# A change to a kernel

A Trainium2 kernel in raw Bass. Each change is traced through the code before it is run; then its result is given, and at the end why.

## The inputs

From the reference program:

~~~python
kernel_name = 'mk_conv_attn_hybrid_d2_conv_nchw256_r2_1ec99b'
~~~

The reference program's inputs, by name, type and shape:

~~~text
x: float32 [32, 128, 32, 32]
L0_conv_Wq: float32 [128, 128]
L0_conv_bq: float32 [128]
L0_conv_Wk: float32 [128, 128]
L0_conv_bk: float32 [128]
L0_conv_Wv: float32 [128, 128]
L0_conv_bv: float32 [128]
L1_attn_in_proj_w: float32 [2, 512, 128]
L1_attn_conv_w: float32 [2, 256, 4]
L1_attn_conv_b: float32 [2, 256]
L1_attn_x_proj_w: float32 [2, 48, 256]
L1_attn_dt_proj_w: float32 [2, 256, 16]
L1_attn_dt_proj_b: float32 [2, 256]
L1_attn_A_log: float32 [2, 256, 16]
L1_attn_Dp: float32 [2, 256]
L1_attn_out_proj_w: float32 [2, 128, 256]
L1_attn_ln_g: float32 [128]
L1_attn_ln_b: float32 [128]
L1_attn_w1: float32 [256, 128]
L1_attn_b1: float32 [256]
L1_attn_w2: float32 [128, 256]
L1_attn_b2: float32 [128]
L1_ffn_attention_mask: float32 [8, 1, 1, 2048]
L1_ffn_wr: float32 [128, 1]
L1_ffn_br: float32 [1]
L1_ffn_w1: float32 [128, 512]
L1_ffn_b1: float32 [512]
L1_ffn_w2: float32 [512, 128]
L1_ffn_b2: float32 [128]
~~~

## The kernel

This version passes the check below. Parts that the changes do not touch are left out, as marked.

~~~python
import concourse.bass as bass
from concourse import mybir
from contextlib import ExitStack
import numpy as np
def conv_attn_mamba_mod_kernel(nc, I, out):
    fp32 = mybir.dt.float32
    bf16 = mybir.dt.bfloat16
    ALU = mybir.AluOpType
    ACT = mybir.ActivationFunctionType
    AX = mybir.AxisListType
    B, C, T = I["x"].shape
    P = 128
    NB = T // P
    BANK = 512
    NCH = T // BANK
    QB = BANK // P
    DIRS, DI, KCONV = I["conv_w"].shape
    NH = DI // P
    DS = I["A_log"].shape[2]
    DR = I["dt_proj_w"].shape[2]
    HM = I["w1"].shape[1] // P
    HF = I["f_w1"].shape[1] // P
    PAD = KCONV - 1
# ... lines 24 to 28 left out
    QUARTERS = DIRS * NCH
    ALL = QUARTERS * DS
    QUAD = 32
    XROWS = 2 * QUAD
    CAR = 4
    HCOLS = BANK + CAR * DS
# ... lines 35 to 108 stand in the diff
    with ctx:
        def sb(name, shape, dtype=fp32):
            return ctx.enter_context(nc.sbuf_tensor(name, shape, dtype))
# ... lines 112 to 118 left out
        ones_row = sb("ones_row", [1, P])
        wq = sb("wq", [C, C])
        wk = sb("wk", [C, C])
# ... lines 122 to 125 left out
        w_z = sb("w_z", [C, DIRS, DI])
        w_conv = sb("w_conv", [C, DIRS, KCONV, DI])
        conv_b = sb("conv_b", [P, DIRS, NH])
        w_rows = sb("w_rows", [P, DIRS, NH, XROWS])
# ... lines 130 to 136 left out
        w1 = sb("w1", [C, HM * P])
        b1 = sb("b1", [P, HM])
        w2 = sb("w2", [P, HM, C])
        b2_rows = sb("b2_rows", [P, C])
        wr = sb("wr", [C, 1])
        wr_cols = sb("wr_cols", [C, P])
        br = sb("br", [P, 1])
        f_w1 = sb("f_w1", [C, HF * P])
        f_b1 = sb("f_b1", [P, HF])
        f_w2 = sb("f_w2", [P, HF, C])
        f_b2 = sb("f_b2", [1, C])
        minus_half = sb("minus_half", [P, NB])
        x_in = sb("x_in", [C, T])
        q = sb("q", [C, T])
        k_all = sb("k_all", [C, T])
# ... lines 152 to 154 left out
        probs_t = sb("probs_t", [P, NB, P])
# ... lines 156 to 166 left out
        xc = sb("xc", [P, QUARTERS, NH, BANK])
# ... lines 168 to 184 left out
        hid = sb("hid", [P, HF, T])
# ... lines 186 to 190 left out
        def by_block(tile):
            return tile.rearrange("p (b c) -> p b c", c=C)
        m_normed, n2 = by_block(tile_a[:, :]), by_block(tile_a[:, :])
        n2c, out_s = tile_b[:, :], tile_b[:, :]
        h1 = hid[:, HM, :]
# ... lines 196 to 199 left out
        ps = ctx.enter_context(nc.psum_tensor("ps", [P, 8, BANK], fp32))
        def banks(n):
            return ps[:, n:n + 2, :].rearrange("p b c -> p (b c)")
        def blocks(n):
            return by_block(banks(n))
        def cols(c):
            return slice(c * BANK, (c + 1) * BANK)
# ... lines 207 to 264 left out
        q_made, k_made, v_made = sem("q_made"), sem("k_made"), sem("v_made")
        q_kept, k_kept, v_kept = sem("q_kept"), sem("k_kept"), sem("v_kept")
        scores_made, max_made, probs_made = sem("scores_made"), sem("max_made"), sem("probs_made")
        probs_turned, probs_kept = sem("probs_turned"), sem("probs_kept")
        attn_made, rinv_made, t1_made = sem("attn_made"), sem("rinv_made"), sem("t1_made")
# ... lines 270 to 277 left out
        xc_made, xc_kept = sem("xc_made"), sem("xc_kept")
        rows_made, rows_kept, c_stored = sem("rows_made"), sem("rows_kept"), sem("c_stored")
# ... lines 280 to 283 left out
        z_made, z_kept = sem("z_made"), sem("z_kept")
        y_turned, y_skip, y_gated = sem("y_turned"), sem("y_skip"), sem("y_gated")
        m_made, m_kept = sem("m_made"), sem("m_kept")
# ... lines 287 to 289 left out
        g_made, y_made, y_kept = sem("g_made"), sem("y_made"), sem("y_kept")
        mt_made, b2_added = sem("mt_made"), sem("b2_added")
        hid1_made, hid1_kept, hid1_leaky = sem("hid1_made"), sem("hid1_kept"), sem("hid1_leaky")
        mlp_made, t2_made, base_made = sem("mlp_made"), sem("t2_made"), sem("base_made")
        w_made, w_row_kept, w_turned, w_col_kept = (sem(n) for n in ("w_made", "w_row_kept", "w_turned", "w_col_kept"))
        counted, summed, w_kept_made = sem("counted"), sem("summed"), sem("w_kept_made")
        hid2_made, hid2_kept, ffn_made, t3_made = (sem(n) for n in ("hid2_made", "hid2_kept", "ffn_made", "t3_made"))
        out_turned, out_kept = sem("out_turned"), sem("out_kept")
        def split(n):
            k, s = divmod(n, DS)
            return k % QUARTERS // NCH, k % NCH, k % 2, s
# ... lines 301 to 308 stand in the diff
            def att(i):
                return Y if i % 2 and not now else X
            def prep(k, per, amount):
                return per * prepared.index(k) + amount
            def closing(k, per, amount):
                return per * closed.index(k) + amount
            def gates(k, per, amount):
                return per * k + amount
            after = ALL + LEAD if nxt else ALL
            with nc.Block() as block:
                @block.sync
                def _(sp):
                    def load_c(n):
                        k, s = divmod(n, DS)
                        if s == 0 and n:
                            sp.wait_ge(c_stored, prep(k - 1, 16, 16))
                        if now and (n >= RING or last and n == RING - 1):
# ... lines 326 to 347 stand in the diff
                        if step < end_step and step + RING < (ALL + AHEAD if nxt else ALL):
                            load_c(step + RING)
                    if nxt and not now:
                        for n in range(AHEAD):
                            load_c(ALL + n)
                    if now:
                        sp.wait_ge(t1_moved, 16)
                    for n in range(RING if now else AHEAD if nxt else 0):
                        sp.wait_ge(c_loaded[n], 16 * (1 if not now else ALL // RING - (n < AHEAD and not nxt)))
# ... lines 357 to 359 left out
                def _(pe):
                    def mm(o, a, b, first=True, last=True):
                        return nc.tensor.matmul(o, a, b, start=first, stop=last)
# ... lines 363 to 366 left out
                    def turn_ub(n, half):
                        if half == 0 and now:
                            if n >= LEAD:
                                pe.wait_ge(ub_made, n - LEAD + 1)
                                pe.wait_ge(ub_made_pool, n - LEAD + 1)
                        elif half == 0:
                            pe.wait_ge(ub_made, n - ALL + 1)
                            pe.wait_ge(ub_made_pool, n - ALL + 1)
                        if now:
                            pe.wait_ge(h_made, NH * (n - 1) + half + 1)
# ... lines 377 to 408 stand in the diff
                        return t
                    def turn_y(k):
                        pe.wait_ge(y_kept, k + left)
                        if k:
                            pe.wait_ge(u_kept, prep(k - 1, 1, 1))
                        for half in range(NH):
# ... lines 415 to 437 stand in the diff
                        for part in due(AT_CONV[k], at):
                            half, tap = divmod(part, KCONV)
                            if part == 0 and k == QUARTERS - 1:
                                pe.wait_ge(ln_kept[0], 1)
                            if tap == 0 and k in closed:
                                pe.wait_ge(y_skip, closing(k, NH, half + 1))
                                if k == 0 and half == 1:
                                    pe.wait_ge(m_kept, closing(0, 1, 1))
                            t = mm(ps[:, Y + half, :], w_conv[:, r, tap, half * P:(half + 1) * P], tokens(r, tap, c),
# ... lines 447 to 460 stand in the diff
                                pe.wait_ge(m_kept, closing(k, 1, 1))
                            elif k < QUARTERS - 1:
                                pe.wait_ge(z_kept, gates(k, NH, NH))
                            for b in range(QB):
                                t = nc.tensor.transpose(ps[:, Y + 1, b * QUAD:(b + 1) * QUAD],
                                                        rows[0:QUAD, b * P:(b + 1) * P], ident[0:QUAD, 0:QUAD])
                            t.then_inc(b_made, 1)
                        if at == AT_DT[k]:
                            pe.wait_ge(rows_kept, prep(k, 1, 1))
# ... lines 470 to 474 left out
                        if at == AT_UT[k]:
                            pe.wait_ge(u_made, prep(k, 1, 1))
# ... lines 477 to 481 left out
                    def finish_last(at):
                        if at == LN_TURN[1]:
                            pe.wait_ge(ln_made[1], NB)
# ... lines 485 to 539 stand in the diff
                            turn_blocks(res, X).then_inc(out_turned, 1)
                    def attend_next(at):
                        if at == AT_XT:
                            pe.wait_ge(x_loaded, 16)
# ... lines 544 to 582 stand in the diff
                                pe.wait_ge(z_kept, gates(QUARTERS - 1, NH, NH))
                            if last:
                                pe.wait_ge(t2_made, 1)
                            turn_blocks(x_tok, X).then_inc(ln_turned[0], 1)
                    def aside(at):
                        for k in closed:
                            close(at, k)
# ... lines 590 to 614 stand in the diff
                                turn_ub(ALL, half)
                @block.scalar
                def _(act):
                    other_tables = [True]
                    def exp_tables():
                        if other_tables[0]:
                            nc.scalar.preload_act_table_set("natural_log_exp_and_others")
                        other_tables[0] = False
                    def decay(n, half):
                        r, c, slot, s = split(n)
                        if s == 0 and n >= DS:
                            act.wait_ge(dt_kept, prep(n // DS - 1, NH, half + 1))
                        if now:
                            act.wait_ge(h_made, NH * (n - 2) + half + 1)
                        exp_tables()
                        act.activation(da[:, n % 2, half, :], dt[:, slot, half, :], ACT.Exp,
                                       scale=a_neg[:, r, half, s:s + 1]).then_inc(da_made, 1)
                    def scale_u(n):
                        r, c, slot, s = split(n)
# ... lines 634 to 651 left out
                    def prepare(at, k):
                        r, slot, side = (k + 1) % QUARTERS // NCH, (k + 1) % QUARTERS, (k + 1) % 2
                        if at == AT_XC[k]:
# ... lines 655 to 659 left out
                            for half in range(NH):
                                act.wait_ge(xc_made, prep(k, NH, half + 1))
                                act.activation(xc[:, slot, half, :], ps[:, Y + half, :], ACT.Silu,
                                               bias=conv_b[:, r, half:half + 1]).then_inc(xc_kept, 1)
                        if at == AT_ROWKEEP[k]:
                            act.wait_ge(rows_made, prep(k, 1, 1))
                            if k and now:
                                act.wait_ge(dt_made, prep(k - 1, NH, NH))
                                act.wait_ge(c_stored, prep(k - 1, 16, 16))
                            act.activation(rows[:], ps[0:XROWS, Y, :], ACT.Copy).then_inc(rows_kept, 1)
                        if at == AT_DTEXP[k]:
# ... lines 671 to 676 stand in the diff
                        normalize(at, 1)
                        if at == LN_KEEP[1]:
                            act.wait_ge(ln_turned[1], 1)
                            act.activation(h1, banks(X), ACT.Identity, bias=ln_b[:], scale=ln_g[:]
                                           ).then_inc(ln_kept[1], 1)
                        for o in due(AT_HID1, at):
                            act.wait_ge(hid1_made, o + 1)
# ... lines 684 to 703 left out
                    def attend_next(at):
# ... lines 705 to 707 left out
                        if at == AT_KKEEP:
                            act.wait_ge(k_made, 1)
                            act.activation(k_all[:], banks(X), ACT.Identity, bias=bk[:]).then_inc(k_kept, 1)
                        if at == AT_VKEEP:
                            act.wait_ge(v_made, 1)
                            act.activation(v_tok[:], blocks(X), ACT.Copy).then_inc(v_kept, 1)
                        for i in due(at_exp, at):
                            exp_tables()
                            act.wait_ge(max_made, i + 1)
                            if i:
# ... lines 718 to 723 stand in the diff
                            act.activation(x_pad[:, PAD:PAD + T], banks(X), ACT.Copy).then_inc(ln_kept[0], 1)
                    def aside(at):
                        for k in prepared:
                            prepare(at, k)
                        if now:
                            for k in due(AT_ZKEEP, at):
                                if k == QUARTERS - 1 or last and k % NCH == 1:
# ... lines 731 to 739 stand in the diff
                            attend_next(at)
                        if last:
                            finish_last(at)
# ... lines 743 to 755 stand in the diff
                                scale_u(ALL + n)
                                for half in range(NH):
                                    decay(ALL + n, half)
                @block.gpsimd
                def _(pool):
                    def scale_u(n):
                        r, c, slot, s = split(n)
                        if s == 0 and n >= DS:
                            pool.wait_ge(u_kept, prep(n // DS - 1, 1, 1))
                            pool.wait_ge(b_kept, prep(n // DS - 1, 1, 1))
# ... lines 766 to 771 left out
                    def times_c(n):
                        r, c, slot, s = split(n)
# ... lines 774 to 783 left out
                    def inverse_deviation(n):
                        pool.wait_ge(ln_var[n], NB)
# ... lines 786 to 790 left out
                        pool.tensor_tensor(rstd[:, n, :], var_eps[:, n, :], minus_half[:], ALU.pow).then_inc(ln_eps[n], 1)
                        pool.wait_ge(ln_eps[n], 3)
                        pool.tensor_tensor(shift[:, n, :], shift[:, n, :], rstd[:, n, :], ALU.mult).then_inc(ln_rstd[n], 1)
# ... lines 794 to 838 stand in the diff
                @block.vector
                def _(dve):
                    def scan(n, half):
                        r, c, slot, s = split(n)
                        at = 0 if c else CAR * (DS - s)
                        if n >= LEAD:
                            dve.wait_ge(da_made, NH * (n - LEAD) + half + 1)
# ... lines 846 to 930 left out
                    def finish_last(at):
# ... lines 932 to 967 left out
                            dve.scalar_tensor_tensor(w_kept[:], heavier[:, 2, :], float(KEPT), w_col[:], ALU.is_lt, ALU.mult
                                                     ).then_inc(w_kept_made, 1)
                        for part in due(AT_T3, at):
# ... lines 971 to 977 stand in the diff
                    def attend_next(at):
                        if at == AT_XTOK:
                            dve.wait_ge(xt_made, 1)
                            dve.tensor_tensor(x_tok[:], blocks(X), bv_rows[:].unsqueeze(1).to_broadcast([P, NB, C]),
                                              ALU.add).then_inc(xt_kept, 1)
                        for i in due(at_max, at):
# ... lines 984 to 994 stand in the diff
                                dve.wait_ge(xt_kept, 1)
                                if now:
                                    dve.wait_ge(t1_moved, 16)
                            dve.wait_ge(rinv_made, i + 1)
                            dve.wait_ge(attn_made, i + 1)
# ... lines 1000 to 1002 left out
                    def aside(at):
                        for k in closed:
                            close(at, k)
                        for k in prepared:
                            prepare(at, k)
                        if nxt:
                            attend_next(at)
                        if last:
                            finish_last(at)
                    for n in range(end_step):
# ... lines 1013 to 1025 stand in the diff
        turn(-1, last=False, now=False, nxt=True)
        turn(0, last=False, now=True, nxt=True)
        with nc.Fori(1, B - 1) as image:
            turn(image, last=True, now=True, nxt=True)
        turn(B - 1, last=True, now=True, nxt=False)
        turn(B, last=True, now=False, nxt=False)
def kernel(**inputs):
# ... lines 1033 to 1036 left out
    P = 128
# ... lines 1038 to 1040 left out
    B, C, H, W = x.shape
    m = {k.removeprefix("L1_attn_"): v for k, v in a.items() if k.startswith("L1_attn_")}
    f = {k.removeprefix("L1_ffn_"): v for k, v in a.items() if k.startswith("L1_ffn_")}
    DIRS, DI, KCONV = m["conv_w"].shape
# ... lines 1045 to 1077 left out
~~~

## The check

Each version is built for the chip and then run in the instruction-level simulator with its race detector on. The run must end, and the outputs must be finite and agree with the reference within bounds. A version can fail by a data race, a semaphore race, a deadlock, NaN or inf, wrong values, a read of memory that it has not written, or a refusal by the build. The simulator fills memory that was never written with NaN and refuses most reads of bytes that still belong to an earlier tile.

## Change 1, to the kernel above

~~~diff
--- before.py
+++ after.py
@@ -35,74 +35,83 @@
     LEAD = 2
     RING = 4
     AHEAD = 2
+    SLOTS = 4
     DB, YA, Y, X = 0, 2, 4, 6
-    def each(h):
-        return tuple(2 * DS * k + h for k in range(QUARTERS))
-    AT_YT = (1, 34, 66, 98)
-    AT_SKIP = (5, 37, 66, 99)
-    STEP_GATE = ((3, 3), (18, 19), (33, 34), (50, 50))
+    AT_YT = (2, 68, 132, 196)
+    AT_SKIP = (10, 74, 132, 198)
+    AT_GATE = ((12, 12), (72, 76), (132, 136), (200, 200))
     AT_CONV = (
-        (5, 5, 7, 7, 9, 12, 12, 13), (37, 38, 39, 39, 41, 42, 44, 47), (66, 68, 68, 68, 70, 71, 72, 74), (102, 103, 103, 104, 106, 107, 107, 109))
-    AT_XC = (15, 46, 74, 110)
-    AT_Z = (15, 47, 76, 77)
-    AT_ZKEEP = (15, 47, 77, 78)
-    AT_ROWS = (16, 49, 79, 112)
-    AT_ROWKEEP = (18, 50, 83, 112)
-    AT_M = (8, 50, 81, 114)
-    AT_MKEEP = (10, 51, 83, 116)
-    AT_B = (18, 51, 87, 114)
-    AT_BKEEP = (20, 53, 87, 116)
-    AT_DT = (21, 52, 87, 116)
-    AT_DTCUT = (23, 55, 88, 118)
-    AT_DTEXP = (22, 54, 89, 119)
-    AT_DTMAX = (25, 56, 90, 120)
-    AT_U = (27, 58, 90, 121)
-    AT_UT = (26, 57, 90, 121)
-    AT_UKEEP = (28, 59, 92, 123)
-    STEP_CSTORE = (9, 28, 42, 54)
-    AT_XT, AT_XTOK = 1, 3
-    AT_Q, AT_QKEEP = 3, 6
-    AT_K, AT_KKEEP = 6, 7
-    AT_V, AT_VKEEP = 11, 11
-    AT_S = (12, 17, 24, 29, 35, 41, 47, 53)
-    AT_MAX = (14, 19, 25, 31, 37, 43, 49, 55)
-    AT_EXP = (14, 19, 27, 31, 37, 42, 48, 55)
-    AT_PT = (14, 20, 25, 31, 38, 44, 50, 55)
-    AT_PTKEEP = (17, 22, 27, 33, 39, 46, 51, 57)
-    AT_PV = (16, 21, 27, 33, 40, 45, 51, 59)
-    AT_T1 = (17, 23, 29, 35, 41, 47, 54, 61)
-    FIRST_S = tuple(12 + 5 * i for i in range(8))
-    FIRST_MAX = tuple(13 + 5 * i for i in range(8))
-    FIRST_EXP = tuple(13 + 5 * i for i in range(8))
-    FIRST_PT = tuple(17 + 5 * i for i in range(8))
-    FIRST_PTKEEP = tuple(18 + 5 * i for i in range(8))
-    FIRST_PV = tuple(18 + 5 * i for i in range(8))
-    FIRST_T1 = tuple(19 + 5 * i for i in range(8))
-    LN_STATS = {0: (38, 62), 1: (2, 12), 2: (78, 81)}
-    LN_AGGR = {0: (40, 62), 1: (2, 14), 2: (80, 81)}
-    STEP_LN = {0: 32, 1: 11, 2: 41}
-    LN_APPLY = {0: (67, 69), 1: (27, 27), 2: (85, 85)}
-    LN_TURN = {0: 85, 1: 61, 2: 88}
-    LN_KEEP = {0: 86, 1: 65, 2: 89}
-    STEP_MT = (7, 7)
-    STEP_B2 = (8, 9)
-    STEP_T1OLD = 5
-    AT_W1 = (66, 70)
-    AT_HID1 = (67, 73)
-    AT_LEAKY = (72, 75)
-    AT_W2 = (75, 76)
-    AT_T2 = 77
-    STEP_BASE = (43, 45)
-    AT_W, AT_WKEEP = 90, 90
-    AT_WTURN, AT_WCOL = 98, 99
-    AT_RANK = (100, 104, 104, 106, 108, 112, 112, 116)
-    AT_WK = 116
-    AT_HID = (99, 102, 103, 106)
-    AT_GELU = (98, 103, 105, 109)
-    AT_FFN = (109, 111, 115, 115)
-    AT_T3 = (117, 117)
-    AT_OUT, AT_OUTKEEP = 118, 123
-    STEP_STORE = 61
+        (10, 10, 14, 14, 18, 24, 24, 26), (74, 76, 78, 78, 82, 84, 88, 94), (132, 136, 136, 136, 140, 142, 144, 148), (204, 206, 206, 208, 212, 214, 214, 218))
+    AT_XC = (30, 92, 148, 220)
+    AT_Z = ((30, 30), (94, 94), (152, 152), (154, 154))
+    AT_ZKEEP = (30, 94, 154, 156)
+    AT_ROWS = ((32, 32), (98, 98), (158, 158), (224, 224))
+    AT_ROWKEEP = (36, 100, 166, 224)
+    AT_M = ((16, 16), (100, 100), (162, 162), (228, 228))
+    AT_MKEEP = (20, 102, 166, 232)
+    AT_B = (36, 102, 174, 228)
+    AT_BKEEP = (40, 106, 174, 232)
+    AT_DT = (42, 104, 174, 232)
+    AT_DTCUT = (46, 110, 176, 236)
+    AT_DTEXP = (44, 108, 178, 238)
+    AT_DTLN = (44, 108, 178, 238)
+    AT_DTMAX = (50, 112, 180, 240)
+    AT_U = (54, 116, 180, 242)
+    AT_UT = (52, 114, 180, 242)
+    AT_UKEEP = (56, 118, 184, 246)
+    AT_CSTORE = (36, 112, 168, 216)
+    AT_XT = 2
+    AT_XTOK = 6
+    AT_Q = (6, 6)
+    AT_QKEEP = 12
+    AT_K = (12, 12)
+    AT_KKEEP = 14
+    AT_V = (22, 22)
+    AT_VKEEP = 22
+    AT_S = (24, 24, 34, 34, 48, 48, 58, 58, 70, 70, 82, 82, 94, 94, 106, 106)
+    AT_MAX = (28, 38, 50, 62, 74, 86, 98, 110)
+    AT_EXP = (28, 38, 54, 62, 74, 84, 96, 110)
+    AT_PT = (28, 40, 50, 62, 76, 88, 100, 110)
+    AT_PTKEEP = (34, 44, 54, 66, 78, 92, 102, 114)
+    AT_RINV = (34, 44, 54, 66, 78, 92, 102, 114)
+    AT_PV = (32, 32, 42, 42, 54, 54, 66, 66, 80, 80, 90, 90, 102, 102, 118, 118)
+    AT_T1 = (34, 46, 58, 70, 82, 94, 108, 122)
+    LN_STATS = {0: (76, 124), 1: (4, 24), 2: (156, 162)}
+    LN_AGGR = {0: (80, 124), 1: (4, 28), 2: (160, 162)}
+    LN_POW = {0: 128, 1: 44, 2: 164}
+    LN_APPLY = {0: (134, 138), 1: (54, 54), 2: (170, 170)}
+    LN_TURN = {0: 170, 1: 122, 2: 176}
+    LN_KEEP = {0: 172, 1: 130, 2: 178}
+    AT_MT = (28, 28)
+    AT_B2 = (32, 36)
+    AT_T1OLD = 20
+    AT_W1 = (132, 132, 140, 140)
+    AT_HID1 = (134, 146)
+    AT_LEAKY = (144, 150)
+    AT_W2 = (150, 150, 152, 152)
+    AT_T2 = 154
+    AT_BASE = (172, 180)
+    AT_W = (180, 180)
+    AT_WKEEP = 180
+    AT_WTURN = 196
+    AT_WCOL = 198
+    AT_RANK = (200, 208, 208, 212, 216, 224, 224, 232)
+    AT_WK = 232
+    AT_HID = (198, 198, 204, 204, 206, 206, 212, 212)
+    AT_GELU = (196, 206, 210, 218)
+    AT_FFN = (218, 218, 222, 222, 230, 230, 230, 230)
+    AT_T3 = (234, 234)
+    AT_OUT = 236
+    AT_OUTKEEP = 246
+    AT_STORE = 244
+    FIRST = SLOTS * 12
+    FIRST_S = tuple(FIRST + 4 * i for i in range(8) for c in range(2))
+    FIRST_MAX = tuple(FIRST + 1 + 4 * i for i in range(8))
+    FIRST_EXP = tuple(FIRST + 1 + 4 * i for i in range(8))
+    FIRST_PT = tuple(FIRST + 4 + 4 * i for i in range(8))
+    FIRST_PTKEEP = tuple(FIRST + 5 + 4 * i for i in range(8))
+    FIRST_PV = tuple(FIRST + 5 + 4 * i for i in range(8) for c in range(2))
+    FIRST_T1 = tuple(FIRST + 6 + 4 * i for i in range(8))
     def due(slots, g):
         return [part for part, at in enumerate(slots) if at == g]
     ctx = ExitStack()
@@ -301,8 +310,8 @@
         def turn(image, last, now, nxt):
             prepared = [k for k in range(QUARTERS) if (now if k < QUARTERS - 1 else nxt)]
             at_s, at_max, at_exp = (AT_S, AT_MAX, AT_EXP) if now else (FIRST_S, FIRST_MAX, FIRST_EXP)
-            at_pt, at_ptkeep, at_pv, at_t1 = ((AT_PT, AT_PTKEEP, AT_PV, AT_T1) if now else
-                                              (FIRST_PT, FIRST_PTKEEP, FIRST_PV, FIRST_T1))
+            at_pt, at_ptkeep, at_rinv, at_pv, at_t1 = ((AT_PT, AT_PTKEEP, AT_RINV, AT_PV, AT_T1) if now else
+                                                       (FIRST_PT, FIRST_PTKEEP, FIRST_PTKEEP, FIRST_PV, FIRST_T1))
             closed = [k for k in range(QUARTERS) if (now if k else last)]
             end_step = ALL if now else 0
             left = 1 if last else 0
@@ -326,22 +335,23 @@
                             sp.wait_ge(g_made, n - RING + 1 + left)
                         sp.dma_start(c_all[:, n % RING, :], c_rows[k % QUARTERS, s:s + 1, :].to_broadcast([P, BANK])
                                      ).then_inc(c_loaded[n % RING], 16)
-                    def aside(step):
-                        for k in due(STEP_CSTORE, step):
+                    def aside(at):
+                        for k in due(AT_CSTORE, at):
                             if k in prepared:
                                 sp.wait_ge(rows_kept, prep(k, 1, 1))
                                 sp.dma_start(c_rows[(k + 1) % QUARTERS], rows[QUAD + DR:XROWS, :]).then_inc(c_stored, 16)
-                        if step == STEP_T1OLD and now:
+                        if at == AT_T1OLD and now:
                             if last:
                                 sp.wait_ge(mt_made, 2)
                             sp.dma_start(t1_old[:], t1[:]).then_inc(t1_moved, 16)
-                        if step == STEP_STORE and last:
+                        if at == AT_STORE and last:
                             sp.wait_ge(out_kept, 1)
                             sp.dma_start(out[image - 1], out_s).then_inc(stored, 16)
                     if nxt:
                         sp.dma_start(x_in[:], I["x"][image + 1]).then_inc(x_loaded, 16)
                     for step in range(ALL):
-                        aside(step)
+                        for part in range(SLOTS):
+                            aside(SLOTS * step + part)
                         if step == 0 and now:
                             for n in range(AHEAD, RING):
                                 load_c(n)
@@ -377,32 +387,32 @@
                         for b in range(QB):
                             t = flip(ps[:, DB + half, b * P:(b + 1) * P], ub[:, n % 2, b, half * P:(half + 1) * P])
                         t.then_inc(dbx_made, 1)
-                    def add_y(n):
+                    def add_y(n, part):
                         k, s = divmod(n, DS)
-                        pe.wait_ge(g_made, n + 1 + left)
-                        if s == 0 and k + left:
-                            pe.wait_ge(y_kept, k + left)
-                        for b in range(QB):
+                        if part == 0:
+                            pe.wait_ge(g_made, n + 1 + left)
+                            if s == 0 and k + left:
+                                pe.wait_ge(y_kept, k + left)
+                        for b in (2 * part, 2 * part + 1):
                             for half in range(NH):
                                 t = add_flip(banks(YA)[:, b * DI + half * P:b * DI + (half + 1) * P],
                                              g[:, n % 2, half, b * P:(b + 1) * P],
                                              s == 0 and b % 2 == 0 and half == 0,
                                              s == DS - 1 and b % 2 == 1 and half == NH - 1)
-                        t.then_inc(y_made, 1)
+                        if part:
+                            t.then_inc(y_made, 1)
                     def tokens(r, tap, c):
                         if r == 0:
                             return x_pad[:, tap + c * BANK:tap + (c + 1) * BANK]
                         at = T + 2 * PAD - 1 - tap - c * BANK
                         return x_pad[:, at:at - BANK:-1]
-                    def gate(k):
+                    def gate(k, half):
                         r, c = divmod(k, NCH)
-                        for half in range(NH):
-                            if k < QUARTERS - 1:
-                                pe.wait_ge(xc_kept, prep(k, NH, half + 1))
-                            else:
-                                pe.wait_ge(z_kept, gates(k - 1, NH, half + 1))
-                            t = mm(ps[:, Y + half, :], w_z[:, r, half * P:(half + 1) * P], tokens(r, PAD, c))
-                        t.then_inc(z_made, 1)
+                        if k < QUARTERS - 1:
+                            pe.wait_ge(xc_kept, prep(k, NH, half + 1))
+                        else:
+                            pe.wait_ge(z_kept, gates(k - 1, NH, half + 1))
+                        mm(ps[:, Y + half, :], w_z[:, r, half * P:(half + 1) * P], tokens(r, PAD, c)).then_inc(z_made, 1)
                     def turn_blocks(src, bank):
                         for i in range(NB):
                             t = flip(banks(bank)[:, i * P:(i + 1) * P], src[:, i, :])
@@ -415,23 +425,25 @@
                             for b in range(QB):
                                 t = flip(ps[:, Y + half, b * P:(b + 1) * P], y_tok[:, b, half * P:(half + 1) * P])
                         t.then_inc(y_turned, 1)
-                    def project(k):
+                    def project(k, part):
                         r, slot = (k - 1) % QUARTERS // NCH, (k - 1) % QUARTERS
-                        pe.wait_ge(y_gated, closing(k, NH, NH))
-                        if k == QUARTERS - 1 and k in prepared:
-                            pe.wait_ge(xc_kept, prep(k, NH, NH))
-                        elif k and k in prepared:
-                            pe.wait_ge(z_kept, gates(k if k < QUARTERS - 2 else k + 1, NH, NH))
-                        for b in range(QB):
+                        if part == 0:
+                            pe.wait_ge(y_gated, closing(k, NH, NH))
+                            if k == QUARTERS - 1 and k in prepared:
+                                pe.wait_ge(xc_kept, prep(k, NH, NH))
+                            elif k and k in prepared:
+                                pe.wait_ge(z_kept, gates(k if k < QUARTERS - 2 else k + 1, NH, NH))
+                        for b in (2 * part, 2 * part + 1):
                             for half in range(NH):
                                 t = mm(ps[:, Y + 1, b * C:(b + 1) * C], xc[:, slot, half, b * P:(b + 1) * P],
                                        w_out[:, r, half, :], half == 0, half == NH - 1)
-                        t.then_inc(m_made, 1)
+                        if part:
+                            t.then_inc(m_made, 1)
                     def close(at, k):
                         if at == AT_YT[k]:
                             turn_y(k)
-                        if at == AT_M[k]:
-                            project(k)
+                        for part in due(AT_M[k], at):
+                            project(k, part)
                     def prepare(at, k):
                         r, c = divmod((k + 1) % QUARTERS, NCH)
                         slot = (k + 1) % QUARTERS
@@ -447,14 +459,14 @@
                                    tap == 0, tap == KCONV - 1)
                             if tap == KCONV - 1:
                                 t.then_inc(xc_made, 1)
-                        if at == AT_ROWS[k]:
-                            pe.wait_ge(xc_kept, prep(k, NH, NH))
-                            if k < QUARTERS - 1:
-                                pe.wait_ge(z_kept, gates(k if k < QUARTERS - 2 else k + 1, NH, 1))
-                            for half in range(NH):
-                                t = mm(ps[0:XROWS, Y, :], w_rows[:, r, half, :], xc[:, slot, half, :],
-                                       half == 0, half == NH - 1)
-                            t.then_inc(rows_made, 1)
+                        for half in due(AT_ROWS[k], at):
+                            if half == 0:
+                                pe.wait_ge(xc_kept, prep(k, NH, NH))
+                                if k < QUARTERS - 1:
+                                    pe.wait_ge(z_kept, gates(k if k < QUARTERS - 2 else k + 1, NH, 1))
+                            t = mm(ps[0:XROWS, Y, :], w_rows[:, r, half, :], xc[:, slot, half, :], half == 0, half == NH - 1)
+                            if half == NH - 1:
+                                t.then_inc(rows_made, 1)
                         if at == AT_B[k]:
                             pe.wait_ge(rows_kept, prep(k, 1, 1))
                             if k and k in closed:
@@ -485,55 +497,57 @@
                             if nxt:
                                 pe.wait_ge(t1_made, NB)
                             turn_blocks(m_normed, X).then_inc(ln_turned[1], 1)
-                        for o in due(AT_W1, at):
-                            if o == 0:
+                        for part in due(AT_W1, at):
+                            o, c = divmod(part, NCH)
+                            if part == 0:
                                 pe.wait_ge(ln_kept[1], 1)
-                            else:
+                            elif c == 0:
                                 pe.wait_ge(hid1_kept, o)
-                            for c in range(NCH):
-                                t = mm(ps[:, X + c, :], w1[:, o * P:(o + 1) * P], h1[:, cols(c)])
-                            t.then_inc(hid1_made, 1)
+                            t = mm(ps[:, X + c, :], w1[:, o * P:(o + 1) * P], h1[:, cols(c)])
+                            if c == NCH - 1:
+                                t.then_inc(hid1_made, 1)
                         for part in due(AT_W2, at):
-                            pe.wait_ge(hid1_leaky, HM)
-                            for b in range(QB):
-                                i = QB * part + b
+                            if part == 0:
+                                pe.wait_ge(hid1_leaky, HM)
+                            for i in (2 * part, 2 * part + 1):
                                 for o in range(HM):
-                                    t = mm(ps[:, X + part, b * C:(b + 1) * C], hid[:, o, i * P:(i + 1) * P], w2[:, o, :],
+                                    t = mm(banks(X)[:, i * C:(i + 1) * C], hid[:, o, i * P:(i + 1) * P], w2[:, o, :],
                                            o == 0, o == HM - 1)
-                            t.then_inc(mlp_made, 1)
+                            if part % 2:
+                                t.then_inc(mlp_made, 1)
                         if at == LN_TURN[2]:
                             pe.wait_ge(ln_made[2], NB)
                             pe.wait_ge(ln_kept[0] if nxt else t2_made, 1)
                             turn_blocks(n2, X).then_inc(ln_turned[2], 1)
-                        if at == AT_W:
+                        for c in due(AT_W, at):
                             pe.wait_ge(ln_kept[2], 1)
-                            for c in range(NCH):
-                                t = mm(ps[:, X + c, :], wr_cols[:], n2c[:, cols(c)])
-                            t.then_inc(w_made, 1)
+                            t = mm(ps[:, X + c, :], wr_cols[:], n2c[:, cols(c)])
+                            if c == NCH - 1:
+                                t.then_inc(w_made, 1)
                         if at == AT_WTURN:
                             pe.wait_ge(w_row_kept, 1)
                             for i in range(NB):
                                 t = nc.tensor.transpose(ps[:, X, i:i + 1], w_row[0:1, i * P:(i + 1) * P],
                                                         ident[0:1, 0:1])
                             t.then_inc(w_turned, 1)
-                        for o in due(AT_HID, at):
-                            if o == 0:
+                        for part in due(AT_HID, at):
+                            o, c = divmod(part, NCH)
+                            if part == 0:
                                 pe.wait_ge(w_col_kept, 1)
-                            else:
+                            elif c == 0:
                                 pe.wait_ge(hid2_kept, o)
-                            for c in range(NCH):
-                                t = mm(ps[:, X + c, :], f_w1[:, o * P:(o + 1) * P], n2c[:, cols(c)])
-                            t.then_inc(hid2_made, 1)
-                        for pair in due(AT_FFN, at):
-                            if pair == 0:
+                            t = mm(ps[:, X + c, :], f_w1[:, o * P:(o + 1) * P], n2c[:, cols(c)])
+                            if c == NCH - 1:
+                                t.then_inc(hid2_made, 1)
+                        for i in due(AT_FFN, at):
+                            if i == 0:
                                 pe.wait_ge(hid2_kept, HF)
-                            if pair % 2 == 0:
-                                mm(by_block(ps[:, X + pair // 2, :]), ones_row[:],
+                            if i % QB == 0:
+                                mm(by_block(ps[:, X + i // QB, :]), ones_row[:],
                                    f_b2[:].unsqueeze(1).to_broadcast([1, QB, C]), True, False)
-                            for i in (2 * pair, 2 * pair + 1):
-                                for o in range(HF):
-                                    t = mm(banks(X)[:, i * C:(i + 1) * C], hid[:, o, i * P:(i + 1) * P], f_w2[:, o, :],
-                                           False, i % QB == QB - 1 and o == HF - 1)
+                            for o in range(HF):
+                                t = mm(banks(X)[:, i * C:(i + 1) * C], hid[:, o, i * P:(i + 1) * P], f_w2[:, o, :],
+                                       False, i % QB == QB - 1 and o == HF - 1)
                             t.then_inc(ffn_made, 1)
                         if at == AT_OUT:
                             pe.wait_ge(t3_made, NB)
@@ -544,39 +558,44 @@
                             for i in range(NB):
                                 t = flip(banks(X)[:, i * C:(i + 1) * C], x_in[:, i * P:(i + 1) * P])
                             t.then_inc(xt_made, 1)
-                        if at == AT_Q:
+                        for c in due(AT_Q, at):
                             pe.wait_ge(xt_kept, 1)
-                            for c in range(NCH):
-                                t = mm(ps[:, X + c, :], wq[:], x_in[:, cols(c)])
-                            t.then_inc(q_made, 1)
-                        if at == AT_K:
+                            t = mm(ps[:, X + c, :], wq[:], x_in[:, cols(c)])
+                            if c == NCH - 1:
+                                t.then_inc(q_made, 1)
+                        for c in due(AT_K, at):
                             pe.wait_ge(q_kept, 1)
-                            for c in range(NCH):
-                                t = mm(ps[:, X + c, :], wk[:], x_in[:, cols(c)])
-                            t.then_inc(k_made, 1)
-                        if at == AT_V:
+                            t = mm(ps[:, X + c, :], wk[:], x_in[:, cols(c)])
+                            if c == NCH - 1:
+                                t.then_inc(k_made, 1)
+                        for c in due(AT_V, at):
                             pe.wait_ge(k_kept, 1)
-                            for i in range(NB):
+                            for i in range(QB * c, QB * (c + 1)):
                                 t = mm(banks(X)[:, i * C:(i + 1) * C], x_in[:, i * P:(i + 1) * P], wv[:])
-                            t.then_inc(v_made, 1)
-                        for i in due(at_s, at):
-                            if i == 0:
+                            if c == NCH - 1:
+                                t.then_inc(v_made, 1)
+                        for part in due(at_s, at):
+                            i, c = divmod(part, NCH)
+                            if part == 0:
                                 pe.wait_ge(v_kept, 1)
-                            elif now or i > 1:
+                            elif c == 0 and (now or i > 1):
                                 pe.wait_ge(t1_made, i if now else i - 1)
-                            for c in range(NCH):
-                                t = mm(ps[:, att(i) + c, :], q[:, i * P:(i + 1) * P], k_all[:, cols(c)])
-                            t.then_inc(scores_made, 1)
+                            t = mm(ps[:, att(i) + c, :], q[:, i * P:(i + 1) * P], k_all[:, cols(c)])
+                            if c == NCH - 1:
+                                t.then_inc(scores_made, 1)
                         for i in due(at_pt, at):
                             pe.wait_ge(probs_made, i + 1)
                             for b in range(NB):
                                 t = flip(banks(att(i))[:, b * P:(b + 1) * P], probs[:, b * P:(b + 1) * P])
                             t.then_inc(probs_turned, 1)
-                        for i in due(at_pv, at):
-                            pe.wait_ge(probs_kept, i + 1)
-                            for b in range(NB):
+                        for part in due(at_pv, at):
+                            i, c = divmod(part, NCH)
+                            if c == 0:
+                                pe.wait_ge(probs_kept, i + 1)
+                            for b in range(QB * c, QB * (c + 1)):
                                 t = mm(ps[:, att(i), 0:C], probs_t[:, b, :], v_tok[:, b, :], b == 0, b == NB - 1)
-                            t.then_inc(attn_made, 1)
+                            if c == NCH - 1:
+                                t.then_inc(attn_made, 1)
                         if at == LN_TURN[0]:
                             pe.wait_ge(ln_made[0], NB)
                             if now:
@@ -590,25 +609,31 @@
                         for k in prepared:
                             prepare(at, k)
                         if now:
-                            for k in due(AT_Z, at):
-                                gate(k)
+                            for k in range(QUARTERS):
+                                for half in due(AT_Z[k], at):
+                                    gate(k, half)
                         if nxt:
                             attend_next(at)
                         if last:
                             finish_last(at)
                     if last and not now:
-                        add_y(-1)
+                        for part in range(2):
+                            add_y(-1, part)
                     for n in range(end_step):
                         if n + 1 < ALL or nxt:
                             turn_ub(n + 1, 0)
-                        aside(2 * n)
+                        aside(SLOTS * n)
                         if n + 1 < ALL or nxt:
                             turn_ub(n + 1, 1)
+                        aside(SLOTS * n + 1)
                         if n or last:
-                            add_y(n - 1)
-                        aside(2 * n + 1)
+                            add_y(n - 1, 0)
+                        aside(SLOTS * n + 2)
+                        if n or last:
+                            add_y(n - 1, 1)
+                        aside(SLOTS * n + 3)
                     if not now:
-                        for at in range(2 * ALL):
+                        for at in range(SLOTS * ALL):
                             aside(at)
                         if nxt:
                             for half in range(NH):
@@ -671,6 +696,8 @@
                             exp_tables()
                             act.wait_ge(dt_cut, prep(k, NH, NH))
                             act.activation(dt[:, side, :, :], dt[:, side, :, :], ACT.Exp).then_inc(dt_exp, 1)
+                        if at == AT_DTLN[k]:
+                            exp_tables()
                             act.wait_ge(dt_exp, prep(k, 1, 1))
                             act.activation(dt[:, side, :, :], dt[:, side, :, :], ACT.Ln, bias=1.0).then_inc(dt_log, 1)
                     def finish_last(at):
@@ -718,6 +745,11 @@
                                 act.wait_ge(probs_turned, i)
                             act.activation(probs[:], banks(att(i)), ACT.Exp, bias=nmax[:, i:i + 1],
                                            accum_out=rowsum[:, i:i + 1]).then_inc(probs_made, 1)
+                        for i in due(at_ptkeep, at):
+                            act.wait_ge(probs_turned, i + 1)
+                            if i:
+                                act.wait_ge(attn_made, i)
+                            act.activation(probs_t[:], blocks(att(i)), ACT.Copy).then_inc(probs_kept, 1)
                         normalize(at, 0)
                         if at == LN_KEEP[0]:
                             act.wait_ge(ln_turned[0], 1)
@@ -731,9 +763,9 @@
                                     act.wait_ge(y_gated, closing((k - 1) % QUARTERS, NH, NH))
                                 if k == QUARTERS - 2:
                                     act.wait_ge(y_gated, closing(k - 1, NH, NH))
-                                act.wait_ge(z_made, gates(k, 1, 1))
                                 other_tables[0] = True
                                 for half in range(NH):
+                                    act.wait_ge(z_made, gates(k, NH, half + 1))
                                     act.activation(sz[:, k % NCH, half, :], ps[:, Y + half, :], ACT.Silu
                                                    ).then_inc(z_kept, 1)
                         if nxt:
@@ -743,13 +775,16 @@
                     for n in range(end_step):
                         if n + LEAD < after:
                             scale_u(n + LEAD)
-                        aside(2 * n)
-                        aside(2 * n + 1)
+                        aside(SLOTS * n)
+                        aside(SLOTS * n + 1)
                         if n + LEAD < after:
-                            for half in range(NH):
-                                decay(n + LEAD, half)
+                            decay(n + LEAD, 0)
+                        aside(SLOTS * n + 2)
+                        if n + LEAD < after:
+                            decay(n + LEAD, 1)
+                        aside(SLOTS * n + 3)
                     if not now:
-                        for at in range(2 * ALL):
+                        for at in range(SLOTS * ALL):
                             aside(at)
                         if nxt:
                             for n in range(LEAD):
@@ -794,45 +829,48 @@
                     def half_sum(o, a, b, part):
                         some = slice(QB * part, QB * (part + 1))
                         return pool.tensor_tensor(o[:, some, :], a[:, some, :], b[:, some, :], ALU.add)
-                    def aside(step):
+                    def aside(at):
                         for k in closed:
                             slot = (k - 1) % QUARTERS
-                            for half in due(STEP_GATE[k], step):
+                            for half in due(AT_GATE[k], at):
                                 pool.wait_ge(y_skip, closing(k, NH, half + 1))
                                 if k:
                                     pool.wait_ge(z_kept, gates(k - 1, NH, half + 1))
                                 pool.tensor_tensor(xc[:, slot, half, :], xc[:, slot, half, :], sz[:, slot % NCH, half, :],
                                                    ALU.mult).then_inc(y_gated, 1)
                         if last:
-                            for part in due(STEP_MT, step):
+                            for part in due(AT_MT, at):
                                 if part == 0:
                                     pool.wait_ge(m_kept, closing(0, 1, 1))
                                 half_sum(res, m_sum, t1_old, part).then_inc(mt_made, 1)
-                            for part in due(STEP_B2, step):
+                            for part in due(AT_B2, at):
                                 pool.wait_ge(mt_made, part + 1)
                                 some = slice(QB * part, QB * (part + 1))
                                 pool.tensor_tensor(res[:, some, :], res[:, some, :],
                                                    b2_rows[:].unsqueeze(1).to_broadcast([P, QB, C]), ALU.add
                                                    ).then_inc(b2_added, 1)
                             for n in (1, 2):
-                                if step == STEP_LN[n]:
+                                if at == LN_POW[n]:
                                     inverse_deviation(n)
-                            for part in due(STEP_BASE, step):
+                            for part in due(AT_BASE, at):
                                 pool.wait_ge(ln_made[2], NB)
                                 half_sum(res, res, n2, part).then_inc(base_made, 1)
-                        if nxt and step == STEP_LN[0]:
+                        if nxt and at == LN_POW[0]:
                             inverse_deviation(0)
                     if last:
                         times_c(-1)
                     for n in range(end_step):
                         if n + LEAD < after:
                             scale_u(n + LEAD)
-                        aside(n)
+                        aside(SLOTS * n)
+                        aside(SLOTS * n + 1)
                         if n < ALL - 1:
                             times_c(n)
+                        aside(SLOTS * n + 2)
+                        aside(SLOTS * n + 3)
                     if not now:
-                        for step in range(ALL):
-                            aside(step)
+                        for at in range(SLOTS * ALL):
+                            aside(at)
                         if nxt:
                             for n in range(LEAD):
                                 scale_u(ALL + n)
@@ -971,7 +1009,7 @@
                             if part == 0:
                                 dve.wait_ge(w_kept_made, 1)
                             dve.wait_ge(base_made, part + 1)
-                            dve.wait_ge(ffn_made, 2 * (part + 1))
+                            dve.wait_ge(ffn_made, QB * (part + 1))
                             for i in range(QB * part, QB * (part + 1)):
                                 dve.scalar_tensor_tensor(res[:, i, :], blocks(X)[:, i, :], w_kept[:, i:i + 1],
                                                          res[:, i, :], ALU.mult, ALU.add).then_inc(t3_made, 1)
@@ -984,11 +1022,8 @@
                             dve.wait_ge(scores_made, i + 1)
                             dve.tensor_reduce(nmax[:, i:i + 1], banks(att(i)), AX.X, ALU.max, negate=True
                                               ).then_inc(max_made, 1)
-                        for i in due(at_ptkeep, at):
-                            dve.wait_ge(probs_turned, i + 1)
-                            if i:
-                                dve.wait_ge(attn_made, i)
-                            dve.tensor_copy(probs_t[:], blocks(att(i))).then_inc(probs_kept, 1)
+                        for i in due(at_rinv, at):
+                            dve.wait_ge(probs_made, i + 1)
                             dve.reciprocal(rinv[:, i:i + 1], rowsum[:, i:i + 1]).then_inc(rinv_made, 1)
                         for i in due(at_t1, at):
                             if i == 0:
@@ -1013,13 +1048,15 @@
                         scan(n, 0)
                         if n % DS == 1 and (n > DS or last):
                             keep_y(n // DS - 1)
-                        aside(2 * n)
+                        aside(SLOTS * n)
+                        aside(SLOTS * n + 1)
                         scan(n, 1)
-                        aside(2 * n + 1)
+                        aside(SLOTS * n + 2)
+                        aside(SLOTS * n + 3)
                     if last and not now:
                         keep_y(-1)
                     if not now:
-                        for at in range(2 * ALL):
+                        for at in range(SLOTS * ALL):
                             aside(at)
             nums = [s.num for s in turn_sems]
             nc.all_engine_barrier(sems_to_clear=range(min(nums), max(nums) + 1))
~~~

### Trace

**Step 1. The hunks in order.**
- Tables: `SLOTS = 4` is new. PE, ACT and DVE times are doubled, Pool and SP step times are multiplied by 4. `AT_DTLN`, `AT_RINV` and new `FIRST_*` tables appear. Several PE tables become nested or doubled.
- `turn`: `at_rinv` is selected.
- SP: `aside` runs four times per step for `c_rows`, `t1_old`, `out`.
- PE: `add_y`, `project`, `gate`, `w_rows`, W1, W2, W, HID, FFN, Q, K, V, S and PV are cut into parts. This touches banks YA, Y, X and semaphores `y_made`, `m_made`, `z_made`, `ffn_made` and others.
- PE main loop: `add_y(n - 1, 0)` and `add_y(n - 1, 1)` now surround `aside(SLOTS * n + 2)`.
- ACT: the Ln has its own slot, the `probs_t` copy arrives, `z_made` is waited per half, and decays sit between asides.
- Pool: four asides surround `times_c(n)`.
- DVE: T3 waits `QB * (part + 1)`, the `probs_t` copy leaves, the reciprocal waits on `probs_made`, and there are four asides per step.

**Step 2. Are the tables a faithful rescale?** The largest slot is 246, old 123, so `2 * ALL` and `4 * ALL` fit ALL = 64, DS = 16, QUARTERS = 4. Samples: `AT_YT` 1, 34, 66, 98 gives 2, 68, 132, 196. `AT_CONV[3]` 102..109 gives 204..218. `STEP_GATE` (18, 19) gives (72, 76). `STEP_CSTORE` 54 gives 216. `LN_TURN` 85, 61, 88 gives 170, 122, 176. The values used with `now` are all even, so only slots 4n and 4n+2 carry work there. `FIRST_*` has odd slots, but it is used only without `now`, where the asides run in one plain sequence.

**Step 3. Do the counts of the split groups hold?** `z_made` now rises once per half. ACT waits `gates(k, NH, half + 1)`, so for k = 0 the waits are 1 and 2, and for k = 3 they are 7 and 8. `ffn_made` rises once per block, 8 in all, and T3 waits 4 and 8. W2 has parts 0..3 with increments at parts 1 and 3, so `mlp_made` still reaches 2. `hid1_made` and `hid2_made` rise only at c = 1, once per o. The counts agree.

**Step 4. Does the cutting change accumulation groups?** `project(k, 0)` covers b 0, 1 and part 1 covers b 2, 3. Each region runs start to stop with half 0 then half 1, inside one call. PV for one i spans two parts, start at b == 0 and stop at b == 7, both parts at the same slot with only their own matmuls between. In `add_y`, start is given at b 0 and b 2, half 0. With DI = 256 these fall at columns 0 and 512, the two YA banks, so each bank gets its own start. No start clears an open group.

**Step 5. Is the moved `probs_t` copy ordered?** ACT waits `probs_turned` i + 1 and `attn_made` i, then reads `blocks(att(i))` and writes `probs_t`. PE waits `probs_kept` i + 1 before PV. DVE's reciprocal reads `rowsum` after `probs_made` i + 1, which is attached to the exp that writes it. At slot 54 ACT does exp 2, then the copy of block 2. PE transposes block 2 at slot 50, waiting for `probs_made` 3. ACT reaches 54 after `decay(15, 0)`, which needs `scan(13, 0)`. That scan's PE producer `turn_ub(13, 0)` was issued before slot 48, so this wait resolves. A ScalarE PSUM read to SBUF is legal.

**Step 6. Does the DVE and PE interleave survive?** DVE at 4n lies after `scan(n, 0)`, and PE at 4n follows `turn_ub(n + 1, 0)`, which waits for that scan. DVE at 4n+2 follows `scan(n, 1)`, and so does PE's. A slot 4n+1 would be dangerous: PE's lies behind `turn_ub(n + 1, 1)`, hence behind `scan(n, 1)`, while DVE's lies before that scan. With `now` no odd slot is filled.

**Step 7. What moved relative to `y_made`?** Formerly PE ran all of `add_y(n - 1)` and then `aside(2 * n + 1)`. Now it runs `add_y(n - 1, 0)`, `aside(4n + 2)`, `add_y(n - 1, 1)`, and the increment is under `if part:`. So work at slot 4n+2 comes before the increment for step n-1. Does anything at such a slot need it?

Middle quarter, k = 1: `turn_y(1)` is at 68, n = 17. The quarter's last `add_y(15, 1)` ran in trip n = 16. DVE's `keep_y(0)` follows `scan(17, 0)`, which directly from PE needs only `turn_ub(17, 0)`. This resolves. Quarters 2 and 3, at 132 (n = 33) and 196 (n = 49), behave the same.

Carried quarter, k = 0, in a turn with `last` and `now`: `AT_YT[0]` = 2, so n = 0 and the slot is 4·0+2. PE's trip 0 is:
1. `turn_ub(1, 0)`, `aside(0)`, `turn_ub(1, 1)`, `aside(1)`.
2. `add_y(-1, 0)`: waits `g_made` 1 and issues blocks b 0, 1, with no increment.
3. `aside(2)`: `closed` includes 0 because `last`. `turn_y(0)` executes `pe.wait_ge(y_kept, k + left)`, that is `y_kept` ≥ 1.
4. `add_y(-1, 1)`: blocks b 2, 3, then the first `y_made` increment.

**Step 8. Who raises `y_kept` to 1?** DVE calls `keep_y(n // DS - 1)` at n = 1 when `last`, which is `keep_y(-1)`, the first of the turn. Its body is left out. Its role follows from printed lines: `add_y(0, 0)` waits `y_kept` ≥ 1 before reusing YA, and `turn_y` reads `y_tok` after it. It therefore copies the finished carried sums out of YA, and needs `add_y(-1)` complete, signalled by `y_made` 1. That increment is item 4, behind the wait of item 3 on PE's own queue. The Trainium skill's TensorE page says only LDWEIGHTS is pulled ahead, while matmuls stay in program order, so item 4 cannot pass item 3.

Could an older count satisfy the wait? The turn ends with `nc.all_engine_barrier(sems_to_clear=...)` over the turn semaphores, and the waits use `left` as a per-turn offset, so `y_kept` starts at zero.

The cycle is closed: PE waits `y_kept` 1, DVE waits `y_made` 1, and `y_made` 1 sits behind PE's wait.

**Step 9. Do the earlier turns avoid it?** `turn(-1)` has neither `last` nor `now`. `turn(0)` has `last=False`, so k = 0 is not in `closed`. `turn(B, ...)` issues both parts before its asides. Each image turn with `last=True, now=True` meets the cycle, and `turn(B - 1, last=True, now=True, nxt=False)` always exists.

**Step 10. Remaining places.** On ACT, `decay(n + 2, 0)` now precedes `aside(4n + 2)`, while `decay(n + 2, 1)` still follows it; its output is consumed only by `scan(n + 2, 1)`, two steps later. On Pool, `times_c(n)` keeps its place after 4n, where all its slots lie. Nothing there is met earlier.

**Step 11. Weighing.** The hang is present on every schedule, since it rests on program order of one queue and two semaphore waits. The only unseen link is `keep_y`'s wait on `y_made`; without that wait the copy would race with PE's writes. The forecast is that the run stops in the first turn with both `last` and `now`, PE held in `turn_y(0)`.

Verdict before the run: it deadlocks (chance of passing: 4 in 100).

### Result

The version deadlocked.

~~~text
DeadlockException: Deadlock detected!
simulate(): machine quiescent with 45 timeline(s) still parked — deadlock:
  core 0 I-1438: parked on SemWait { wait: SyncWait { sync_type: semaphore, id: 117, ant_name: Some("probs_kept"), wait_mode: sem_ge_imm, wait_value: Some(6), wait_reg: None }, receive_overhead_ns: 29 }
  core 0 I-2742: parked on SemWait { wait: SyncWait { sync_type: semaphore, id: 143, ant_name: Some("xc_made"), wait_mode: sem_ge_imm, wait_value: Some(4), wait_reg: None }, receive_overhead_ns: 8 }
  core 0 I-3291: parked on SemWait { wait: SyncWait { sync_type: semaphore, id: 175, ant_name: Some("y_made"), wait_mode: sem_ge_imm, wait_value: Some(22), wait_reg: None }, receive_overhead_ns: 35 }
[cut]
~~~

## Trying a fix

PE is parked on `probs_kept` 6, before PV of block 5 at slot 90. ACT raises it at `AT_PTKEEP[5]` = 92, but `prepare` runs first there. `AT_XC[1]` = 92 waits `xc_made` 4, which PE raises at `AT_CONV[1]`'s last tap, slot 94, behind its wait. `y_made` 22 follows `add_y(21, 1)`, also behind slot 90; its waiter is likely `times_c(23)`. The numbers fit `left` = 0, `turn(0)`; the message is cut. Moving the `probs_t` copy from DVE to ACT closed this cycle, which the trace missed. A repair must put the copy before slot 92's convolution wait: 90 suffices, since `AT_PT[5]` is 88. PV 0 and 1 also precede their copies, without a returning edge. Steps 7 and 8 name a later cycle, mended too: slot 3 returns `turn_y(0)` behind `add_y(-1, 1)`.

~~~diff
--- before.py
+++ after.py
@@ -38,5 +38,5 @@
     SLOTS = 4
     DB, YA, Y, X = 0, 2, 4, 6
-    AT_YT = (2, 68, 132, 196)
+    AT_YT = (3, 68, 132, 196)
     AT_SKIP = (10, 74, 132, 198)
     AT_GATE = ((12, 12), (72, 76), (132, 136), (200, 200))
@@ -73,5 +73,5 @@
     AT_EXP = (28, 38, 54, 62, 74, 84, 96, 110)
     AT_PT = (28, 40, 50, 62, 76, 88, 100, 110)
-    AT_PTKEEP = (34, 44, 54, 66, 78, 92, 102, 114)
+    AT_PTKEEP = (34, 44, 54, 66, 78, 90, 102, 114)
     AT_RINV = (34, 44, 54, 66, 78, 92, 102, 114)
     AT_PV = (32, 32, 42, 42, 54, 54, 66, 66, 80, 80, 90, 90, 102, 102, 118, 118)
~~~

At slot 90 ACT needs only `probs_turned` 6 from PE's slot 88 and `attn_made` 5 from slot 80, so `probs_kept` 6 arrives and PE goes on to slot 94. With `turn_y(0)` at slot 3, `y_made` 1 is issued before `y_kept` 1 is awaited. No count, bank or buffer changes. The remaining risk is another cycle in the turns with `last`, which the first hang hid, or a wait in a left-out line; the printed slots show none. Chance of passing: 80 in 100.

The patched version passed the check.

The run confirms that the two edits together end the hang and that nothing else stops the check; the patched version was not run on a chip. The patch cures the fault and gives up no part of the change: the copy stays on ACT. No run tested either edit alone, so the need for `AT_YT[0]` = 3, which rests on the left-out `keep_y`, is not proven. The copy did not have to move, as the try's "must" says: with `AT_XC[1]` at slot 94 the copy at 92 would precede the convolution wait, which also breaks the first cycle (not run). Behind slot 94 it would close another: at 94 ACT waits for `z_made` 3, which PE's `gate(1, 0)` raises only after `xc_kept` 3.

## Why change 1 failed

The rule is the code's waits plus program order: two in-order queues hang when each holds, behind its own wait, the increment that the other awaits. The Trainium skill's PSUM page calls ScalarE's queue strict FIFO and keeps matmuls in order, so a chip would hang too (not run).

Before the change DVE made the `probs_t` copy, so it did not queue behind ACT's Silu wait.

The trace in hindsight. The outcome was reached by a wrong cause. Steps 7 and 8 decided it, with `turn_y(0)` ahead of `add_y(-1, 1)`; the run stopped earlier, at `probs_kept` 6.

Step 10, "Nothing there is met earlier", is false: ACT's slot 92 closes a cycle at n = 22 to 23 with `left` = 0, while the trace's needs `last`. Step 11, "the run stops in the first turn with both `last` and `now`", is false: `y_made` 22 still missing fits `turn(0)`; with `left` = 1 it is reached by `add_y(20, 1)`.

Step 5 traced block 2 only, where no XC wait stands in front in its own slot. Step 8 rested on the left-out `keep_y`; its cycle is likely real, but no run reached it. The patched version lacks it: `AT_YT[0]` = 3 follows `add_y(-1, 1)`.

To carry over. When a copy moves to another engine's in-order queue, list for every block, not a sample, the waits now ahead of it in that queue, in its own slot and in earlier ones, and check that their producers are not issued behind a wait for that copy.
